# A change to a kernel

A Trainium2 kernel in raw Bass. Each change is traced through the code before it is run; then its result is given, and at the end why.

## The inputs

From the reference program:

~~~python
kernel_name = 'mk_xattn_seq_d1_seqx_r4_0bd340'
~~~

The reference program's inputs, by name, type and shape:

~~~text
x: float32 [8, 112, 256]
ctx_1024: float32 [8, 375, 256]
L0_xattn_W_qkv: float32 [768, 256]
L0_xattn_b_qkv: float32 [768]
L0_xattn_W_o: float32 [256, 256]
L0_xattn_b_o: float32 [256]
L0_xattn_ln_gamma: float32 [256]
L0_xattn_ln_beta: float32 [256]
~~~

## The kernel

This version passes the check below. Parts that the changes do not touch are left out, as marked.

~~~python
from contextlib import ExitStack
import numpy as np
import concourse.bass as bass
from concourse import mybir
F32 = mybir.dt.float32
F32R = mybir.dt.float32r
ACT = mybir.ActivationFunctionType
ALU = mybir.AluOpType
AX_X = mybir.AxisListType.X
B, Q, KV, D, H, DK = 8, 112, 375, 256, 16, 16
EPS = 1e-5
PART = 128
EC = D // PART
NC = 3
KC = KV // NC
KVP = KV + 1
NP = H // 2
NG = H // 4
UNITS = NG * NC
GB = 3
VW = DK + 1
SIDES = 2 * DK
KROW = NP * KVP
Q_STACKS = ((0, 1), (1, 3), (3, 6), (6, B))
NQ = len(Q_STACKS)
HP = NP // 2
SPREAD = PART // SIDES
PRODUCTS = ((0, 0), (0, 1), (1, 0))
AHEAD, V_AHEAD = 3, 2
VR = V_AHEAD + 1
PR = 3 * NC
MR = 3
U_OUT, U_OT, U_BIAS, U_Q, U_CONTEXT = 0, 6, 0, 11, 5
U_K = ((9, 11), (8, 10))
U_V = (2, 3, 4)
HALF = UNITS // 2
NORM_WITH = {3: 0, 4: 1, 5: 2, 6: 3, 7: 5}
U_MT = (8, 7, 6, 6, 6, 6, 5)
EARLY_HEADS = 16
EARLY_JOBS = {1: ("Q", 1, 0), 3: ("Q", 1, 1), 5: ("V", 1, 0), 7: ("V", 1, 1), 9: ("MT", 0, 0), 10: ("V", 1, 2),
              13: ("K", 2, 0), 15: ("K", 2, 1)}
FIRST_JOBS = {1: (("MT", 0, 1),), 5: (("Q", 2, 0),), 6: (("Q", 2, 1),)}
S0_JOBS = [("Q", 0, 0), ("K", 1, 0), ("V", 1, 0), ("MT", 0, 0)]
S1_JOBS = [("Q", 0, 1), ("K", 1, 1), ("V", 1, 1)]
M0_JOBS = [("K", 0, 0), ("V", 0, 0), ("Q", 1, 0), ("K", 2, 0), ("V", 2, 0), ("Q", 2, 0), ("K", 3, 0)]
M1_JOBS = [("K", 0, 1), ("V", 0, 1), ("Q", 1, 1), ("K", 2, 1), ("MT", 0, 1), ("V", 2, 1), ("Q", 2, 1), ("MT", 1), ("K", 3, 1)]
for _i in range(1, B - V_AHEAD):
    if _i == 2:
        M1_JOBS.append(("BIAS",))
    if _i >= 3:
        M1_JOBS.append(("OUT", _i - 3))
    M0_JOBS.append(("V", _i + V_AHEAD, 0))
    M1_JOBS.append(("V", _i + V_AHEAD, 1))
    M0_JOBS.append(("MT", _i + 1))
    M1_JOBS.append(("OT", _i - 1))
    if _i + AHEAD < B:
        M0_JOBS.append(("K", _i + AHEAD, 0))
        M1_JOBS.append(("K", _i + AHEAD, 1))
    if _i in (1, 2):
        M0_JOBS.append(("Q", 3, _i - 1))
M0_JOBS += [("OT", 5), ("MT", 7), ("OT", 6), ("OT_HALF", 0), ("ONT_HALF", 0)]
M1_JOBS += [("OUT", 3), ("ONT", 4), ("OUT", 4), ("OUT", 5), ("ONT", 6), ("OUT", 6), ("OT_HALF", 1), ("ONT_HALF", 1)]
JOBS = (M0_JOBS, M1_JOBS, S0_JOBS, S1_JOBS, [("OUT", B - 1)])
HEADS = (2, 2, 2, 1, 2, 1, 1, 1, 2, 1, 1, 1)
FIRST_HEADS = ((2, 2, 2, 2, 2, 2, 2, 2, 1, 1, 1, 1), (2, 2, 2, 2, 2, 2, 1, 1, 1, 1, 1, 1))
MAX_HEADS = []
for _n in range(B * UNITS):
    _h = MAX_HEADS[-1].stop if MAX_HEADS else EARLY_HEADS
    _i, _u = divmod(_n, UNITS)
    MAX_HEADS.append(range(_h, min(B * H, _h + (FIRST_HEADS[_i] if _i < len(FIRST_HEADS) else HEADS)[_u])))
assert MAX_HEADS[-1].stop == B * H
def build(nc, x_nat, xT, ctxT, wT, woT, b_cols, bv_cols, b_o, gamma, beta, out):
    ctx = ExitStack()
    with ctx:
        def sb(name, shape, dt=F32):
            return ctx.enter_context(nc.sbuf_tensor(name, shape, dt))
        def sem(name):
            return ctx.enter_context(nc.semaphore(name))
# ... lines 79 to 105 left out
        o_raw = [sb(f"o_raw{i}", [PART, NG * Q]) for i in range(2)]
        bv_rows = o_raw[1][:, 0:EC * Q].rearrange("p (e q) -> p e q", e=EC)
        shift_half = [sb(f"shift_half{t}", [NP, 2, Q], F32R) for t in range(2)]
        rden = sb("rden", [Q, H, 1])
        o_norm = [sb(f"o_norm{i}", [Q, H, DK]) for i in range(2)]
        o_normT = [sb(f"o_normT{i}", [PART, EC, Q]) for i in range(2)]
        z = [sb(f"z{i}", [Q, D]) for i in range(2)]
        stats = sb("stats", [Q, 6])
        mv = [sb(f"mv{i}", [Q, 2]) for i in range(2)]
        var_eps = sb("var_eps", [Q, 1])
        minus_half = sb("minus_half", [Q, 1])
        rstd = sb("rstd", [Q, 1])
        yo = [sb(f"yo{i}", [Q, D]) for i in range(2)]
        def bank(name):
            return ctx.enter_context(nc.psum_tensor(name, [PART, 512], F32))
        st_bank = [bank(f"st_bank{i}") for i in range(2)]
        mx_bank = [bank(f"mx_bank{i}") for i in range(MR)]
        pv_bank = bank("pv_bank")
        m_bank = [bank(f"m_bank{i}") for i in range(2)] + st_bank + mx_bank[1:2]
        bqk_in, bv_in, const_in, xb_in = sem("bqk_in"), sem("bv_in"), sem("const_in"), sem("xb_in")
        w_in = [sem(f"w_in{k}") for k in range(3)]
        x_in = [sem(f"x_in{g}") for g in range(NQ)]
        c_in = [sem(f"c_in{i}") for i in range(2)]
        q_in = [[sem(f"q_in{k}_{side}") for side in range(2)] for k in range(NQ)]
        k_in = [[sem(f"k_in{i}_{t}") for t in range(2)] for i in range(3)]
        shift_in = [sem(f"shift_in{i}") for i in range(2)]
        half_in = [sem(f"half_in{t}") for t in range(2)]
        stored = [sem(f"stored{i}") for i in range(2)]
        w_hi, w_lo, wv_lo, x_hi, x_lo = sem("w_hi"), sem("w_lo"), sem("wv_lo"), sem("x_hi"), sem("x_lo")
        c_hi, c_lo, c_pad = sem("c_hi"), sem("c_lo"), sem("c_pad")
        ident_clear, ident_ready = sem("ident_clear"), sem("ident_ready")
# ... lines 137 to 139 left out
        v_ones, bv_ready = sem("v_ones"), sem("bv_ready")
        m_full = [sem(f"m_full{i}") for i in range(len(JOBS))]
        q_hi, q_lo, k_hi, k_lo = sem("q_hi"), sem("q_lo"), sem("k_hi"), sem("k_lo")
        k_taken = sem("k_taken")
        v_ready = sem("v_ready")
        max_full, max_read = sem("max_full"), sem("max_read")
        shift_hi, shift_ready = sem("shift_hi"), sem("shift_ready")
        st_full, exp_done, pv_done = sem("st_full"), sem("exp_done"), sem("pv_done")
        o_raw_ready, rden_ready = sem("o_raw_ready"), sem("rden_ready")
        o_norm_ready, o_normT_ready = sem("o_norm_ready"), sem("o_normT_ready")
        bias_ready, xb_ready = sem("bias_ready"), sem("xb_ready")
        z_ready, stats_ready, mv_ready = sem("z_ready"), sem("stats_ready"), sem("mv_ready")
        half_ready, var_ready = sem("half_ready"), sem("var_ready")
        half_taken, half_norm, half_normT = sem("half_taken"), sem("half_norm"), sem("half_normT")
        last_scaled, last_ready = sem("last_scaled"), sem("last_ready")
        rstd_ready, y_ready, y_scaled, yo_ready = sem("rstd_ready"), sem("y_ready"), sem("y_scaled"), sem("yo_ready")
        W_ORDER = (1, 0, 2)
        WIDE = UNITS * (B - 2) + HALF
        SINGLE = UNITS * (B - 2) + NC
        wide_ring = st_bank + mx_bank[0:1]
        def pv_of(b, g):
            return pv_bank if b < B - 1 or g < NG // 2 else mx_bank[2]
        def st_of(n):
            return st_bank[n % 2] if n < WIDE else wide_ring[(n - WIDE) % len(wide_ring)]
        WARM = 4
        def q_stack_of(b):
            return [b0 <= b < b1 for b0, b1 in Q_STACKS].index(True)
        def m_job(*job):
            m = [job in jobs for jobs in JOBS].index(True)
            return m, JOBS[m].index(job)
        last_read = {
            "Q": lambda k, t: (q_lo, 2 * k + t + 1),
            "K": lambda b, t: (k_lo, 2 * b + t + 1) if b < AHEAD else (k_taken, 2 * (b - AHEAD) + t + 1),
            "V": lambda b, n: (v_ready, 2 * b + n + 1),
            "BIAS": lambda: (bias_ready, 1),
            "MT": lambda b, *half: ((o_normT_ready, NORM_WITH[b] + 1) if b in NORM_WITH else
                                    (shift_ready, half[0] + 1 if b == 0 else b + 2)),
            "OT": lambda b: (o_norm_ready, b + 1),
            "ONT": lambda b: (o_normT_ready, b + 1),
            "OUT": lambda b: (z_ready, b + 1),
            "OT_HALF": lambda k: (half_norm, k + 1),
            "ONT_HALF": lambda k: (half_normT, k + 1),
        }
        def wait_full(eng, *job):
            m, n = m_job(*job)
            eng.wait_ge(m_full[m], n + 1)
            return m_bank[m]
        def q_pair(a):
            return 2 * (a % HP) + a // HP
        def q_parts(k):
            return q_first if k == 0 else q_hl
        def q_width(k):
            return (Q_STACKS[k][1] - Q_STACKS[k][0]) * Q
        def q_rows(k):
            return slice(Q_STACKS[k][0] * Q, Q_STACKS[k][1] * Q)
        def stack_q(queue, k, side):
            n = Q_STACKS[k][1] - Q_STACKS[k][0]
# ... lines 197 to 207 left out
        def stack_shift_half(queue, t, part):
            row = SPREAD * (part + 1) - 1
            to = q_stack[0][row:row + 1, :, :, 0, :].rearrange("p s a q -> p (s a) q")
            queue.dma_start(to[:, t:2 * NP:2, :].bitcast(F32),
                            shift_half[t][:, part, :].bitcast(F32)).then_inc(half_in[t], 16)
        block = ctx.enter_context(nc.Block())
        @block.sync
        def _(sp):
# ... lines 216 to 218 left out
            def load_x(k):
                sp.dma_start(x_raw[:, :, q_rows(k)], xsrc[:, :, q_rows(k)]).then_inc(x_in[k], 16)
            def load_context(b):
                if b >= 2:
                    sp.wait_ge(c_lo, b - 1)
                sp.dma_start(c_raw[b % 2][:, :, 0:KV], csrc[:, :, b, :]).then_inc(c_in[b % 2], 16)
            def load_w(k):
                sp.dma_start(w_raw[:, :, k * D:(k + 1) * D], wsrc[:, :, k * D:(k + 1) * D]).then_inc(w_in[k], 16)
# ... lines 227 to 235 left out
            def stack_k(b, t):
                sp.wait_ge(k_hi, 2 * b + t + 1)
                sp.wait_ge(k_lo, 2 * b + t + 1)
                if b >= 3:
                    sp.wait_ge(st_full, UNITS * (b - 2))
                else:
                    sp.wait_ge(k_ones[b], 1)
# ... lines 243 to 248 left out
            def store(b):
                if b < B - 1:
                    sp.wait_ge(yo_ready, b + 1)
                else:
                    sp.wait_ge(last_ready, 1)
                sp.dma_start(out[b], yo[b % 2][:, :]).then_inc(stored[b % 2], 16)
# ... lines 255 to 267 left out
            def stack_shift(b):
                k = q_stack_of(b)
                to = q_stack[k][:, :, :, b - Q_STACKS[k][0], :].rearrange("p s a q -> p (s a) q")
                for part, ready in enumerate((shift_hi, shift_ready)):
                    sp.wait_ge(ready, b + 2)
                    row = SPREAD * (part + 1) - 1
                    sp.dma_start(to[row:row + 1, :, :].bitcast(F32),
                                 shift[b % 2][:, part, :].bitcast(F32)).then_inc(shift_in[b % 2], 16)
# ... lines 276 to 293 left out
        def _(pool):
# ... lines 295 to 308 left out
            def context_lo(b):
                pool.wait_ge(c_hi, b + 1)
                nc.gpsimd.tensor_tensor(c_hl[b % 2][:, 1, :, :], c_raw[b % 2][:, :, :],
                                        c_hl[b % 2][:, 0, :, :].bitcast(F32), op=ALU.subtract).then_inc(c_lo, 1)
# ... lines 313 to 323 left out
            def clear_q():
                for t in range(2):
                    wait_full(pool, "Q", 3, t)
                for side in range(2):
                    for a in range(NP):
                        last = nc.gpsimd.memset(q_stack[3][:, side, a, :, :].bitcast(F32), 0.0)
                last.then_inc(q_clear[3], 1)
            def subtract_k(b, t):
                pool.wait_ge(k_hi, 2 * b + t + 1)
                nc.gpsimd.tensor_tensor(k_hl[b % 2][:, 1, t, :], k_full[:, t, :], k_hl[b % 2][:, 0, t, :].bitcast(F32),
                                        op=ALU.subtract).then_inc(k_lo, 1)
            def bias_into_x(half):
                pool.wait_ge(bias_ready, 1)
                pool.wait_ge(xb_in, 16)
                for b in range(B // 2 * half, B // 2 * (half + 1)):
                    nc.gpsimd.tensor_tensor(xb[:, b, :], xb[:, b, :], bo_rows[:, :], op=ALU.add).then_inc(xb_ready, 1)
            pool.wait_ge(half_ready, 1)
            def load_rest():
                for tile, source in ((bv, bv_cols), (wo, woT.rearrange("(e p) n -> p e n", p=PART))):
                    pool.dma_start(tile[:], source).then_inc(bv_in, 16)
                for tile, source in ((bo_rows, b_o), (g_rows, gamma), (be_rows, beta)):
                    pool.dma_start(tile[:], source.partition_broadcast(Q)).then_inc(const_in, 16)
                pool.wait_ge(x_lo, NQ)
                pool.dma_start(xb[:, :, :], x_nat.rearrange("b q d -> q b d")).then_inc(xb_in, 16)
            def inverse_deviation(b):
                pool.wait_ge(mv_ready, b + 1)
                if b < B - 1:
                    nc.gpsimd.tensor_scalar(var_eps[:, :], mv[b % 2][:, 1:2], EPS, None,
                                            op0=ALU.add).then_inc(var_ready, 1)
                pool.wait_ge(var_ready, b + 1)
                nc.gpsimd.tensor_tensor(rstd[:, :], var_eps[:, :], minus_half[:, :],
                                        op=ALU.pow).then_inc(rstd_ready, 1)
            def scale_rows(b):
                pool.wait_ge(rstd_ready, b + 1)
                if b >= 2:
                    pool.wait_ge(stored[b % 2], 16 * (b // 2))
                nc.gpsimd.tensor_scalar(yo[b % 2][:, :], z[b % 2][:, :], mv[b % 2][:, 0:1], rstd[:, 0:1],
                                        op0=ALU.subtract, op1=ALU.mult).then_inc(y_ready, 1)
                pool.wait_ge(y_ready, b + 1)
                nc.gpsimd.tensor_tensor(yo[b % 2][:, :], yo[b % 2][:, :], g_rows[:, :],
                                        op=ALU.mult).then_inc(y_scaled, 1)
                pool.wait_ge(y_scaled, b + 1)
                nc.gpsimd.tensor_tensor(yo[b % 2][:, :], yo[b % 2][:, :], be_rows[:, :],
                                        op=ALU.add).then_inc(yo_ready, 1)
# ... lines 368 to 389 left out
        def _(act):
            wsrc = wT.rearrange("(e p) n -> p e n", p=PART)
            def load_w(k):
                act.dma_start(w_raw[:, :, k * D:(k + 1) * D], wsrc[:, :, k * D:(k + 1) * D]).then_inc(w_in[k], 16)
            load_w(1)
            act.dma_start(bqk[:, :], b_cols).then_inc(bqk_in, 16)
            def x_hi_part(k):
                act.wait_ge(x_in[k], 16)
                nc.scalar.copy(x_hl[:, 0, :, q_rows(k)], x_raw[:, :, q_rows(k)]).then_inc(x_hi, 1)
            def w_hi_part(k):
                act.wait_ge(w_in[k], 16)
                nc.scalar.copy(w_hl[0][:, :, k * D:(k + 1) * D], w_raw[:, :, k * D:(k + 1) * D]).then_inc(w_hi, 1)
            def context_hi(b):
                act.wait_ge(c_in[b % 2], 16 * (b // 2 + 1))
                if b < 2:
                    act.wait_ge(c_pad, b + 1)
                else:
                    wait_full(act, "V", b - 2, 1)
                nc.scalar.copy(c_hl[b % 2][:, 0, :, :], c_raw[b % 2][:, :, :]).then_inc(c_hi, 1)
            def q_hi_part(k, t):
                src = wait_full(act, "Q", k, t)
                if k >= 2:
                    for side in range(2):
                        act.wait_ge(q_in[k - 1][side], 48)
                n = Q_STACKS[k][1] - Q_STACKS[k][0]
                nc.scalar.activation(q_parts(k)[:, 0, t, 0:n, :],
                                     src[:, 0:q_width(k)].rearrange("p (b q) -> p b q", b=n),
                                     ACT.Identity,
                                     bias=bqk[:, t:t + 1]).then_inc(q_hi, 1)
            def k_hi_part(b, t):
                src = wait_full(act, "K", b, t)
                if b >= 2:
                    act.wait_ge(k_in[(b - 2) % 3][t], 48 * ((b - 2) // 3 + 1))
                nc.scalar.activation(k_hl[b % 2][:, 0, t, :], src[:, 0:KVP], ACT.Identity,
                                     bias=bqk[:, 2 + t:3 + t]).then_inc(k_hi, 1)
            def take_k(b, t):
                src = wait_full(act, "K", b, t)
                if b > AHEAD:
                    act.wait_ge(k_lo, 2 * (b - 1) + t + 1)
                nc.scalar.activation(k_full[:, t, :], src[:, 0:KVP], ACT.Identity,
                                     bias=bqk[:, 2 + t:3 + t]).then_inc(k_taken, 1)
                act.wait_ge(k_taken, 2 * (b - AHEAD) + t + 1)
                act.wait_ge(k_in[(b - 2) % 3][t], 48 * ((b - 2) // 3 + 1))
                nc.scalar.copy(k_hl[b % 2][:, 0, t, :], k_full[:, t, :]).then_inc(k_hi, 1)
            def v_part(b, n):
                src = wait_full(act, "V", b, n)
                if b >= VR:
                    act.wait_ge(pv_done, NG * (b - VR + 1))
                else:
                    act.wait_ge(v_ones, b + 1)
                c0, chunks = (0, 2) if n == 0 else (2, 1)
                nc.scalar.copy(v_sb[b % VR][0:KC, c0:c0 + chunks, :, 0:DK],
                               src[0:KC, 0:chunks * D].rearrange("p (c h d) -> p c h d", c=chunks, h=H)
                               ).then_inc(v_ready, 1)
# ... lines 444 to 469 left out
                k_hi_part(2, t)
            context_hi(3)
            act.wait_ge(w_lo, 2)
            act.wait_ge(wv_lo, 1)
            def take_o(b):
                act.wait_ge(pv_done, NG * (b + 1))
                if b == 1:
                    wait_full(act, "BIAS")
                if b >= 2:
                    m, n = m_job("OT", b - 2)
                    act.wait_ge(m_full[m], n + 1)
                nc.scalar.copy(o_raw[b % 2][:, :], pv_bank[:, 0:NG * Q]).then_inc(o_raw_ready, 1)
            def take_half(k):
                b = B - 1
                act.wait_ge(pv_done, NG * b + NG // 2 * (k + 1))
                if k == 0:
                    wait_full(act, "OT", b - 2)
                at = slice(NG // 2 * Q * k, NG // 2 * Q * (k + 1))
                nc.scalar.copy(o_raw[b % 2][:, at], pv_of(b, NG // 2 * k)[:, at]).then_inc(half_taken, 1)
            def take_half_t(k):
                src = wait_full(act, "ONT_HALF", k)
                nc.scalar.copy(o_normT[(B - 1) % 2][:, k, :], src[:, 0:Q]).then_inc(half_normT, 1)
            def take_o_norm_t(b, *job):
                src = wait_full(act, *job)
                if job[0] == "MT":
                    act.wait_ge(shift_ready, job[1] + 2)
                nc.scalar.copy(o_normT[b % 2][:, :, :],
                               src[:, 0:EC * Q].rearrange("p (k q) -> p k q", k=EC)).then_inc(o_normT_ready, 1)
            for i in range(B):
                for u in range(UNITS):
                    n = UNITS * i + u
                    act.wait_ge(st_full, n + 1)
                    if n >= PR:
                        act.wait_ge(pv_done, (n - PR) // NC + 1)
                    nc.scalar.activation(
                        p_tile[0:KC, n % PR, :, :],
                        st_of(n)[0:KC, 0:4 * Q].rearrange("p (j q) -> p j q", j=4),
                        ACT.Exp, scale=float(DK) ** -0.5).then_inc(exp_done, 1)
                    if u == 1 and i == 0:
                        act.wait_ge(shift_ready, 2)
# ... lines 510 to 519 left out
                    if u == U_Q and i in (1, 2):
                        q_hi_part(3, i - 1)
                    if u == U_CONTEXT and i + AHEAD + 1 < B:
                        context_hi(i + AHEAD + 1)
                    if i + 1 < B and u == min(U_MT[i] + 1, UNITS - 1):
                        if i + 1 in NORM_WITH:
                            take_o_norm_t(NORM_WITH[i + 1], "MT", i + 1)
                    if u == 3 and i == 6:
                        take_o_norm_t(4, "ONT", 4)
                    if u == 6 and i == B - 1:
                        take_o_norm_t(B - 2, "ONT", B - 2)
                    if u == 9 and i == B - 1:
                        take_half(0)
            take_half_t(0)
            take_half(1)
            take_half_t(1)
        @block.vector
        def _(dve):
            for i in range(2):
                nc.vector.memset(c_raw[i][:, :, KV:KVP], 0.0).then_inc(c_pad, 1)
            nc.vector.memset(v_sb[0][:, :, :, :], 1.0).then_inc(v_ones, 1)
            nc.vector.memset(pv_bank[:, :], 0.0).then_inc(pv_clear, 1)
            def x_lo_part(k):
                dve.wait_ge(x_hi, k + 1)
                at = q_rows(k)
                nc.vector.tensor_tensor(x_hl[:, 1, :, at], x_raw[:, :, at], x_hl[:, 0, :, at].bitcast(F32),
                                        op=ALU.subtract).then_inc(x_lo, 1)
            def w_lo_part(k):
                dve.wait_ge(w_hi, W_ORDER.index(k) + 1)
                at = slice(k * D, (k + 1) * D)
                nc.vector.tensor_tensor(w_hl[1][:, :, at], w_raw[:, :, at], w_hl[0][:, :, at].bitcast(F32),
                                        op=ALU.subtract).then_inc(w_lo, 1)
            def context_lo(b):
                dve.wait_ge(c_hi, b + 1)
                nc.vector.tensor_tensor(c_hl[b % 2][:, 1, :, :], c_raw[b % 2][:, :, :],
                                        c_hl[b % 2][:, 0, :, :].bitcast(F32), op=ALU.subtract).then_inc(c_lo, 1)
            def q_lo_part(k, t):
                m, _ = m_job("Q", k, t)
                dve.wait_ge(q_hi, 2 * k + t + 1)
                n = Q_STACKS[k][1] - Q_STACKS[k][0]
                nc.vector.scalar_tensor_tensor(
                    out=q_parts(k)[:, 1, t, 0:n, :],
                    in0=m_bank[m][:, 0:q_width(k)].rearrange("p (b q) -> p b q", b=n),
                    scalar=bqk[:, t:t + 1], in1=q_parts(k)[:, 0, t, 0:n, :].bitcast(F32),
                    op0=ALU.add, op1=ALU.subtract).then_inc(q_lo, 1)
            def k_lo_part(b, t):
                m, _ = m_job("K", b, t)
                dve.wait_ge(k_hi, 2 * b + t + 1)
                nc.vector.scalar_tensor_tensor(
                    out=k_hl[b % 2][:, 1, t, :], in0=m_bank[m][:, 0:KVP], scalar=bqk[:, 2 + t:3 + t],
                    in1=k_hl[b % 2][:, 0, t, :].bitcast(F32), op0=ALU.add, op1=ALU.subtract).then_inc(k_lo, 1)
            def bias_rows():
                src = wait_full(dve, "BIAS")
                dve.wait_ge(const_in, 48)
                nc.vector.tensor_tensor(bo_rows[:, :], src[0:Q, 0:D], bo_rows[:, :], op=ALU.add).then_inc(bias_ready, 1)
            context_lo(0)
            w_lo_part(1)
# ... lines 577 to 584 left out
            for i in range(1, VR):
                nc.vector.memset(v_sb[i][:, :, :, DK:VW], 1.0).then_inc(v_ones, 1)
            x_lo_part(1)
            for t in range(2):
                k_lo_part(1, t)
            def head_max(n):
                b, h = n // H, n % H
                dve.wait_ge(max_full, n + 1)
                nc.vector.tensor_reduce(mx[b % 2][:, h % 2, q_pair(h // 2):q_pair(h // 2) + 1], mx_bank[n % MR][0:Q, 0:KV],
                                        axis=AX_X, op=ALU.max, negate=True).then_inc(max_read, 1)
            def split_shift(src, to, n):
                nc.vector.tensor_copy(to[:, 0, :], src).then_inc(shift_hi, 1)
                dve.wait_ge(shift_hi, n)
                nc.vector.tensor_tensor(to[:, 1, :], src, to[:, 0, :].bitcast(F32), op=ALU.subtract).then_inc(shift_ready, 1)
            def take_shift_half(t):
                src = wait_full(dve, "MT", 0, t)
                split_shift(src[0:NP, 0:Q], shift_half[t], t + 1)
            def take_shift(b):
                src = wait_full(dve, "MT", b)
                if b >= 3:
                    dve.wait_ge(shift_in[b % 2], 32 * ((b - 1) // 2))
                split_shift(src[0:2 * NP, D:D + Q], shift[b % 2], b + 2)
            def normalise(b):
                src = wait_full(dve, "OT", b)[0:Q, :].rearrange("p (h c) -> p h c", h=H)
                nc.vector.reciprocal(rden[:, :, :], src[:, :, DK:VW]).then_inc(rden_ready, 1)
                dve.wait_ge(rden_ready, b + 1)
                nc.vector.tensor_tensor(o_norm[b % 2][:, :, :], src[:, :, 0:DK],
                                        rden[:, :, :].to_broadcast([Q, H, DK]), op=ALU.mult
                                        ).then_inc(o_norm_ready, 1)
            def layer_norm(b):
                src = wait_full(dve, "OUT", b)
                dve.wait_ge(xb_ready, b + 1)
                if b >= 2:
                    dve.wait_ge(y_ready, b - 1)
                nc.vector.tensor_tensor(z[b % 2][:, :], src[0:Q, D:2 * D], xb[:, b, :], op=ALU.add).then_inc(z_ready, 1)
                dve.wait_ge(z_ready, b + 1)
                nc.vector.bn_stats(stats[:, :], z[b % 2][:, :]).then_inc(stats_ready, 1)
                dve.wait_ge(stats_ready, b + 1)
                nc.vector.bn_aggr(mv[b % 2][:, :], stats[:, :]).then_inc(mv_ready, 1)
            def take_bv():
                dve.wait_ge(bv_in, 32)
                for e in range(EC):
                    last = nc.vector.tensor_copy(bv_rows[:, e, :], bv[:, e:e + 1].to_broadcast([PART, Q]))
                last.then_inc(bv_ready, 1)
            for n in range(EARLY_HEADS):
                head_max(n)
# ... lines 631 to 636 left out
            for i in range(B):
                for u in range(UNITS):
# ... lines 639 to 660 left out
                        normalise(5)
                    if u == 5 and i == 6:
                        layer_norm(4)
                    if u == 4 and i == B - 1:
                        normalise(B - 2)
                    if u == 8 and i == B - 1:
                        layer_norm(B - 2)
                    if u == 8 and i == B - 2:
                        dve.wait_ge(max_read, B * H)
                        nc.vector.memset(mx_bank[2][:, :], 0.0).then_inc(pv_clear, 1)
                    for n in heads[1:]:
                        head_max(n)
            def normalise_half(k):
                src = wait_full(dve, "OT_HALF", k)[0:Q, 0:H // 2 * PART // 4].rearrange("p (h c) -> p h c", h=H // 2)
                at = slice(H // 2 * k, H // 2 * (k + 1))
                nc.vector.reciprocal(rden[:, at, :], src[:, :, DK:VW]).then_inc(rden_ready, 1)
                dve.wait_ge(rden_ready, B + k)
                nc.vector.tensor_tensor(o_norm[(B - 1) % 2][:, at, :], src[:, :, 0:DK],
                                        rden[:, at, :].to_broadcast([Q, H // 2, DK]), op=ALU.mult
                                        ).then_inc(half_norm, 1)
            normalise_half(0)
            normalise_half(1)
            b = B - 1
            last = wait_full(dve, "OUT", b)[0:Q, D:2 * D]
            nc.vector.bn_stats(stats[:, :], last).then_inc(stats_ready, 1)
            dve.wait_ge(stats_ready, b + 1)
            dve.wait_ge(y_ready, b - 1)
            nc.vector.bn_aggr(mv[b % 2][:, :], stats[:, :]).then_inc(mv_ready, 1)
            dve.wait_ge(mv_ready, b + 1)
            dve.wait_ge(rstd_ready, b)
            nc.vector.tensor_scalar(var_eps[:, :], mv[b % 2][:, 1:2], EPS, None, op0=ALU.add).then_inc(var_ready, 1)
            dve.wait_ge(const_in, 48)
            dve.wait_ge(stored[b % 2], 16 * (b // 2))
            nc.vector.scalar_tensor_tensor(out=yo[b % 2][:, :], in0=last, scalar=mv[b % 2][:, 0:1],
                                           in1=g_rows[:, :], op0=ALU.subtract, op1=ALU.mult).then_inc(last_scaled, 1)
            dve.wait_ge(last_scaled, 1)
            dve.wait_ge(rstd_ready, B)
            nc.vector.scalar_tensor_tensor(out=yo[b % 2][:, :], in0=yo[b % 2][:, :], scalar=rstd[:, 0:1],
                                           in1=be_rows[:, :], op0=ALU.mult, op1=ALU.add).then_inc(last_ready, 1)
        @block.tensor
        def _(pe):
            def claim(*job):
                m, n = m_job(*job)
                if n >= 1:
                    kind, *at = JOBS[m][n - 1]
                    done, count = last_read[kind](*at)
                    pe.wait_ge(done, count)
                return m_bank[m], m_full[m]
            def project(dst, lhs, rhs, hi, rhs_lo, lhs_lo):
                for k, ((a, c), parts) in enumerate(zip(PRODUCTS, (hi, (rhs_lo,), (lhs_lo,)))):
                    for semaphore, count in parts:
                        pe.wait_ge(semaphore, count)
                    for e in range(EC):
                        last = nc.tensor.matmul(dst, lhs(a, e), rhs(c, e), start=(k + e == 0),
                                                stop=(k == len(PRODUCTS) - 1 and e == EC - 1))
                return last
            def w_split(k):
                return W_ORDER.index(k) + 1
            def q_project(k, t):
                dst, full = claim("Q", k, t)
                project(dst[:, 0:q_width(k)], lambda a, e: w_hl[a][:, e, t * PART:(t + 1) * PART],
                        lambda a, e: x_hl[:, a, e, q_rows(k)],
                        ((x_hi, k + 1), (w_hi, w_split(0))), (x_lo, k + 1), (w_lo, w_split(0))).then_inc(full, 1)
            def k_project(b, t):
                dst, full = claim("K", b, t)
                project(dst[:, 0:KVP], lambda a, e: w_hl[a][:, e, D + t * PART:D + (t + 1) * PART],
                        lambda a, e: c_hl[b % 2][:, a, e, :],
                        ((c_hi, b + 1), (w_hi, w_split(1))), (c_lo, b + 1), (w_lo, w_split(1))).then_inc(full, 1)
            def v_project(b, c):
                if c != 1:
                    claim("V", b, c // 2)
                m, _ = m_job("V", b, c // 2)
                last = project(m_bank[m][0:KC, (c % 2) * D:(c % 2 + 1) * D],
                               lambda a, e: c_hl[b % 2][:, a, e, c * KC:(c + 1) * KC],
                               lambda a, e: w_hl[a][:, e, 2 * D:3 * D],
                               ((c_hi, b + 1), (w_hi, w_split(2))), (wv_lo, 1), (c_lo, b + 1))
                if c != 0:
                    last.then_inc(m_full[m], 1)
            def scores_for_max(n):
                b, h = n // H, n % H
                if h % (H // 2) == 0:
                    pe.wait_ge(k_in[b % 3][h // (H // 2)], 48 * (b // 3 + 1))
                k = q_stack_of(b)
                if h < 2 and b == Q_STACKS[k][0]:
                    pe.wait_ge(q_in[k][h], 48)
                if n >= MR:
                    pe.wait_ge(max_read, n - MR + 1)
                side = h % 2
                nc.tensor.matmul(mx_bank[n % MR][0:Q, 0:KVP],
                                 q_stack[k][:, side, q_pair(h // 2), b - Q_STACKS[k][0], :],
                                 k_stack[b % 3][:, h // 2, :], start=True, stop=True).then_inc(max_full, 1)
            def transpose_max_half(t):
                dst, full = claim("MT", 0, t)
                pe.wait_ge(max_read, H // 2 * (t + 1))
                nc.tensor.transpose(dst[0:NP, 0:Q], mx[0][:, :, :].rearrange("q s a -> q (s a)")[:, t:2 * NP:2],
                                    ident[0:Q, 0:Q]).then_inc(full, 1)
            def transpose_max(b):
                dst, full = claim("MT", b)
                pe.wait_ge(max_read, H * (b + 1))
                if b in NORM_WITH:
                    norm_columns(dst, NORM_WITH[b])
                nc.tensor.transpose(dst[0:2 * NP, D:D + Q], mx[b % 2][:, :, :].rearrange("q s a -> q (s a)"),
                                    ident[0:Q, 0:Q]).then_inc(full, 1)
            def shifted_scores(i, u):
                n, g, c = UNITS * i + u, u // NC, u % NC
                qk = q_stack_of(i)
                if i == 0 and u % HALF == 0:
                    pe.wait_ge(half_in[u // HALF], 32)
                if i >= 1 and u == 0:
                    pe.wait_ge(shift_in[i % 2], 32 * ((i + 1) // 2))
                if n < WIDE + 2:
                    if n >= 2:
                        pe.wait_ge(exp_done, n - 1)
                elif n < WIDE + len(wide_ring):
                    pe.wait_ge(max_read, B * H)
                else:
                    pe.wait_ge(exp_done, n - len(wide_ring) + 1)
                for k in range(2):
                    last = nc.tensor.matmul(st_of(n)[0:KC, k * 2 * Q:(k + 1) * 2 * Q],
                                            k_stack[i % 3][:, 2 * g + k, c * KC:(c + 1) * KC],
                                            q_stack[qk][:, :, q_pair(2 * g + k), i - Q_STACKS[qk][0], :], start=True, stop=True)
                last.then_inc(st_full, 1)
            def values(b, g, chunks=range(NC)):
                pe.wait_ge(exp_done, UNITS * b + NC * g + chunks[-1] + 1)
                if g == 0 and chunks[0] == 0:
                    pe.wait_ge(v_ready, 2 * b + 2)
                    if b >= 1:
                        pe.wait_ge(o_raw_ready, b)
                if b == B - 1 and g == NG // 2:
                    pe.wait_ge(pv_clear, 2)
                for c in chunks:
                    for j in range(4):
                        last = nc.tensor.matmul(pv_of(b, g)[32 * j:32 * j + VW, g * Q:(g + 1) * Q],
                                                v_sb[b % VR][0:KC, c, 4 * g + j, :],
                                                p_tile[0:KC, (UNITS * b + NC * g + c) % PR, j, :],
                                                start=(c == 0), stop=(c == NC - 1))
                if chunks[-1] == NC - 1:
                    last.then_inc(pv_done, 1)
            def transpose_o(b):
                dst, full = claim("OT", b)
                pe.wait_ge(o_raw_ready, b + 1)
                for g in range(NG):
                    last = nc.tensor.transpose(dst[0:Q, g * PART:(g + 1) * PART],
                                               o_raw[b % 2][:, g * Q:(g + 1) * Q], ident[:, :])
                last.then_inc(full, 1)
            def norm_columns(dst, b):
                pe.wait_ge(o_norm_ready, b + 1)
                flat = o_norm[b % 2][:, :, :].rearrange("q h d -> q (h d)")
                for k in range(EC):
                    last = nc.tensor.transpose(dst[:, k * Q:(k + 1) * Q], flat[:, k * PART:(k + 1) * PART],
                                               ident[0:Q, 0:Q])
                return last
            def transpose_o_norm(b):
                dst, full = claim("ONT", b)
                norm_columns(dst, b).then_inc(full, 1)
            def out_project(b):
                dst, full = claim("OUT", b)
                pe.wait_ge(o_normT_ready, b + 1)
                for k in range(EC):
                    last = nc.tensor.matmul(dst[0:Q, D:2 * D], o_normT[b % 2][:, k, :], wo[:, k, :],
                                            start=(k == 0), stop=(k == EC - 1))
                last.then_inc(full, 1)
            def transpose_half(k):
                dst, full = claim("OT_HALF", k)
                pe.wait_ge(half_taken, k + 1)
                for g in range(2):
                    at = (NG // 2 * k + g) * Q
                    last = nc.tensor.transpose(dst[0:Q, g * PART:(g + 1) * PART], o_raw[(B - 1) % 2][:, at:at + Q],
                                               ident[:, :])
                last.then_inc(full, 1)
            def residual():
                dst, _ = claim("OUT", B - 1)
                pe.wait_ge(max_read, B * H)
                pe.wait_ge(xb_ready, B)
                nc.tensor.matmul(dst[0:Q, D:2 * D], ident[0:Q, 0:Q], xb[:, B - 1, :], start=True, stop=False)
            def transpose_norm_half(k):
                dst, full = claim("ONT_HALF", k)
                pe.wait_ge(half_norm, k + 1)
                flat = o_norm[(B - 1) % 2][:, :, :].rearrange("q h d -> q (h d)")
                nc.tensor.transpose(dst[:, 0:Q], flat[:, k * PART:(k + 1) * PART], ident[0:Q, 0:Q]).then_inc(full, 1)
            def out_half(k):
                pe.wait_ge(half_normT, k + 1)
                m, _ = m_job("OUT", B - 1)
                last = nc.tensor.matmul(m_bank[m][0:Q, D:2 * D], o_normT[(B - 1) % 2][:, k, :], wo[:, k, :],
                                        start=False, stop=(k == 1))
                if k == 1:
                    last.then_inc(m_full[m], 1)
            def bias_of_values():
                pe.wait_ge(bv_ready, 1)
                dst, full = claim("BIAS")
                for e in range(EC):
                    last = nc.tensor.matmul(dst[0:Q, 0:D], bv_rows[:, e, :], wo[:, e, :], start=(e == 0),
                                            stop=(e == EC - 1))
                last.then_inc(full, 1)
            pe.wait_ge(v_ones, 1)
            flat = v_sb[0][:, :, :, :].rearrange("p c h d -> p (c h d)")
            for _ in range(WARM):
# ... lines 858 to 867 left out
            for n in range(EARLY_HEADS):
                scores_for_max(n)
                if n in EARLY_JOBS:
                    kind, *at = EARLY_JOBS[n]
                    if n == 9:
                        pe.wait_ge(ident_ready, 1)
                    projects[kind](*at)
            pe.wait_ge(v_ready, 4)
            pe.wait_ge(pv_clear, 1)
            for i in range(B):
                for u in range(UNITS):
                    n = UNITS * i + u
                    heads = MAX_HEADS[n]
                    shifted_scores(i, u)
                    for h in heads[:1]:
                        scores_for_max(h)
                    if i == B - 1 and u in (5, 8, 11):
                        values(i, u // NC - 1)
                    elif n >= SINGLE and u % NC == 1 + (n > WIDE) and not (i == B - 1 and u > 2):
                        values(*divmod(n // NC - 1, NG))
                    elif n < SINGLE and u % HALF == 1 and n > 2:
                        for group in (n // NC - 2, n // NC - 1):
                            values(*divmod(group, NG))
                    if i == 0:
                        for kind, *at in FIRST_JOBS.get(u, ()):
                            projects[kind](*at)
                    if u == U_BIAS and i == 2:
                        bias_of_values()
                    if u == U_OUT and i >= 3:
                        out_project(i - 3 if i < B - 1 else B - 3)
                    if u == 2 and i == 6:
                        transpose_o_norm(4)
# ... lines 900 to 902 left out
                        out_project(4)
                    if i + 1 < B and u == U_MT[i]:
                        transpose_max(i + 1)
                    if u == U_OT and 1 <= i <= 5:
                        transpose_o(i - 1)
                    if u == 4 and i == B - 1:
                        transpose_o(B - 2)
                    if u == 6 and i == B - 1:
                        transpose_o_norm(B - 2)
                    if u == 8 and i == B - 1:
                        out_project(B - 2)
                    if u == UNITS - 1 and i == B - 1:
                        transpose_half(0)
                        residual()
                    if i + V_AHEAD < B and u in U_V:
                        v_project(i + V_AHEAD, U_V.index(u))
                    if i + AHEAD < B and u in U_K[min(i, 1)]:
                        k_project(i + AHEAD, U_K[min(i, 1)].index(u))
                    if u == U_Q and i in (1, 2):
                        q_project(3, i - 1)
                    for h in heads[1:]:
                        scores_for_max(h)
            values(B - 1, NG - 1, range(NC - 1))
            values(B - 1, NG - 1, range(NC - 1, NC))
            transpose_norm_half(0)
            out_half(0)
            transpose_half(1)
            transpose_norm_half(1)
            out_half(1)
def by_stack(a):
    rest = a.shape[1:]
    return a.reshape(2, 4, 2, DK, *rest).transpose(0, 2, 3, 1, *range(4, 4 + len(rest))).reshape(D, *rest)
def kernel(x, ctx_1024, L0_xattn_W_qkv, L0_xattn_b_qkv, L0_xattn_W_o, L0_xattn_b_o, L0_xattn_ln_gamma,
           L0_xattn_ln_beta):
    import concourse.bacc as bacc
    from concourse.bass_utils import run_bass_kernel_spmd
    x, ctx_1024, w, b, w_o = (np.asarray(a) for a in (x, ctx_1024, L0_xattn_W_qkv, L0_xattn_b_qkv, L0_xattn_W_o))
    w_rows = np.concatenate([by_stack(w[0:D]), by_stack(w[D:2 * D]), w[2 * D:]])
    b_qk = np.concatenate([by_stack(b[0:D]), by_stack(b[D:2 * D])])
# ... lines 942 to 955 left out
    args = [nc.dram_tensor(name, a.shape, mybir.dt.from_np(a.dtype), kind="ExternalInput").ap()
            for name, a in arrays.items()]
    out = nc.dram_tensor("out", (B, Q, D), F32, kind="ExternalOutput").ap()
# ... lines 959 to 961 left out
~~~

## The check

Each version is built for the chip and then run in the instruction-level simulator with its race detector on. The run must end, and the outputs must be finite and agree with the reference within bounds. A version can fail by a data race, a semaphore race, a deadlock, NaN or inf, wrong values, a read of memory that it has not written, or a refusal by the build. The simulator fills memory that was never written with NaN and refuses most reads of bytes that still belong to an earlier tile. The race detector takes semaphore waits and drains, with what follows from them, as order. Queue order serves between TensorE's matmuls and transposes, except in the row-tile case below; on another engine it does not order a compute instruction's write after an earlier compute instruction's read, whatever the distance. It also counts as data races, when nothing orders them, two engines on one PSUM bank and 32-partition quadrant, reads included; two matmuls from different row tiles of one tiling mode into one bank and quadrant; and two Pool instructions in which different Q7 cores both read or both write the same 16 partitions, the cores being counted from each operand's start partition. A wait on an engine's compute instruction covers its earlier compute instructions. Most reads of SBUF or PSUM bytes last written under another tensor's name are refused, padding included.

## Change 1, to the kernel above

~~~diff
--- before.py
+++ after.py
@@ -58,9 +58,11 @@
         M1_JOBS.append(("K", _i + AHEAD, 1))
     if _i in (1, 2):
         M0_JOBS.append(("Q", 3, _i - 1))
-M0_JOBS += [("OT", 5), ("MT", 7), ("OT", 6), ("OT_HALF", 0), ("ONT_HALF", 0)]
-M1_JOBS += [("OUT", 3), ("ONT", 4), ("OUT", 4), ("OUT", 5), ("ONT", 6), ("OUT", 6), ("OT_HALF", 1), ("ONT_HALF", 1)]
-JOBS = (M0_JOBS, M1_JOBS, S0_JOBS, S1_JOBS, [("OUT", B - 1)])
+M0_JOBS += [("OT", 5), ("MT", 7), ("OT", 6), ("OT_LAST", 0), ("OT_LAST", 2)]
+M1_JOBS += [("OUT", 3), ("ONT", 4), ("OUT", 4), ("OUT", 5), ("ONT", 6), ("OUT", 6), ("OUT", B - 1)]
+S0_JOBS += [("ONT_HALF", 0), ("ONT_HALF", 1)]
+S1_JOBS.append(("OT_LAST", 1))
+JOBS = (M0_JOBS, M1_JOBS, S0_JOBS, S1_JOBS)
 HEADS = (2, 2, 2, 1, 2, 1, 1, 1, 2, 1, 1, 1)
 FIRST_HEADS = ((2, 2, 2, 2, 2, 2, 2, 2, 1, 1, 1, 1), (2, 2, 2, 2, 2, 2, 1, 1, 1, 1, 1, 1))
 MAX_HEADS = []
@@ -121,7 +123,7 @@
         st_bank = [bank(f"st_bank{i}") for i in range(2)]
         mx_bank = [bank(f"mx_bank{i}") for i in range(MR)]
         pv_bank = bank("pv_bank")
-        m_bank = [bank(f"m_bank{i}") for i in range(2)] + st_bank + mx_bank[1:2]
+        m_bank = [bank(f"m_bank{i}") for i in range(2)] + st_bank
         bqk_in, bv_in, const_in, xb_in = sem("bqk_in"), sem("bv_in"), sem("const_in"), sem("xb_in")
         w_in = [sem(f"w_in{k}") for k in range(3)]
         x_in = [sem(f"x_in{g}") for g in range(NQ)]
@@ -150,15 +152,21 @@
         bias_ready, xb_ready = sem("bias_ready"), sem("xb_ready")
         z_ready, stats_ready, mv_ready = sem("z_ready"), sem("stats_ready"), sem("mv_ready")
         half_ready, var_ready = sem("half_ready"), sem("var_ready")
-        half_taken, half_norm, half_normT = sem("half_taken"), sem("half_norm"), sem("half_normT")
+        last_taken = [sem(f"last_taken{k}") for k in range(3)]
+        last_norm, half_normT = sem("last_norm"), sem("half_normT")
         last_scaled, last_ready = sem("last_scaled"), sem("last_ready")
         rstd_ready, y_ready, y_scaled, yo_ready = sem("rstd_ready"), sem("y_ready"), sem("y_scaled"), sem("yo_ready")
         W_ORDER = (1, 0, 2)
-        WIDE = UNITS * (B - 2) + HALF
+        WIDE = UNITS * (B - 2) + 4
+        LATE = WIDE + 2
         SINGLE = UNITS * (B - 2) + NC
-        wide_ring = st_bank + mx_bank[0:1]
+        wide_ring = st_bank + mx_bank[0:2]
+        LAST = (slice(0, 2), slice(2, 3), slice(3, 4))
         def pv_of(b, g):
-            return pv_bank if b < B - 1 or g < NG // 2 else mx_bank[2]
+            return pv_bank if b < B - 1 or g != NG // 2 else mx_bank[2]
+        def take_last(copy, k):
+            at = slice(LAST[k].start * Q, LAST[k].stop * Q)
+            copy(o_raw[(B - 1) % 2][:, at], pv_of(B - 1, LAST[k].start)[:, at]).then_inc(last_taken[k], 1)
         def st_of(n):
             return st_bank[n % 2] if n < WIDE else wide_ring[(n - WIDE) % len(wide_ring)]
         WARM = 4
@@ -177,7 +185,7 @@
             "OT": lambda b: (o_norm_ready, b + 1),
             "ONT": lambda b: (o_normT_ready, b + 1),
             "OUT": lambda b: (z_ready, b + 1),
-            "OT_HALF": lambda k: (half_norm, k + 1),
+            "OT_LAST": lambda k: (last_norm, k + 1),
             "ONT_HALF": lambda k: (half_normT, k + 1),
         }
         def wait_full(eng, *job):
@@ -479,13 +487,10 @@
                     m, n = m_job("OT", b - 2)
                     act.wait_ge(m_full[m], n + 1)
                 nc.scalar.copy(o_raw[b % 2][:, :], pv_bank[:, 0:NG * Q]).then_inc(o_raw_ready, 1)
-            def take_half(k):
-                b = B - 1
-                act.wait_ge(pv_done, NG * b + NG // 2 * (k + 1))
-                if k == 0:
-                    wait_full(act, "OT", b - 2)
-                at = slice(NG // 2 * Q * k, NG // 2 * Q * (k + 1))
-                nc.scalar.copy(o_raw[b % 2][:, at], pv_of(b, NG // 2 * k)[:, at]).then_inc(half_taken, 1)
+            def take_first_half():
+                act.wait_ge(pv_done, NG * (B - 1) + LAST[0].stop)
+                wait_full(act, "OT", B - 3)
+                take_last(nc.scalar.copy, 0)
             def take_half_t(k):
                 src = wait_full(act, "ONT_HALF", k)
                 nc.scalar.copy(o_normT[(B - 1) % 2][:, k, :], src[:, 0:Q]).then_inc(half_normT, 1)
@@ -529,9 +534,10 @@
                     if u == 6 and i == B - 1:
                         take_o_norm_t(B - 2, "ONT", B - 2)
                     if u == 9 and i == B - 1:
-                        take_half(0)
+                        take_first_half()
+            act.wait_ge(pv_done, NG * B)
+            take_last(nc.scalar.copy, 2)
             take_half_t(0)
-            take_half(1)
             take_half_t(1)
         @block.vector
         def _(dve):
@@ -670,16 +676,20 @@
                         nc.vector.memset(mx_bank[2][:, :], 0.0).then_inc(pv_clear, 1)
                     for n in heads[1:]:
                         head_max(n)
-            def normalise_half(k):
-                src = wait_full(dve, "OT_HALF", k)[0:Q, 0:H // 2 * PART // 4].rearrange("p (h c) -> p h c", h=H // 2)
-                at = slice(H // 2 * k, H // 2 * (k + 1))
+            def normalise_last(k):
+                g0, n = LAST[k].start, LAST[k].stop - LAST[k].start
+                src = wait_full(dve, "OT_LAST", k)[0:Q, 0:n * PART].rearrange("p (h c) -> p h c", h=4 * n)
+                at = slice(4 * g0, 4 * (g0 + n))
                 nc.vector.reciprocal(rden[:, at, :], src[:, :, DK:VW]).then_inc(rden_ready, 1)
                 dve.wait_ge(rden_ready, B + k)
                 nc.vector.tensor_tensor(o_norm[(B - 1) % 2][:, at, :], src[:, :, 0:DK],
-                                        rden[:, at, :].to_broadcast([Q, H // 2, DK]), op=ALU.mult
-                                        ).then_inc(half_norm, 1)
-            normalise_half(0)
-            normalise_half(1)
+                                        rden[:, at, :].to_broadcast([Q, 4 * n, DK]), op=ALU.mult
+                                        ).then_inc(last_norm, 1)
+            dve.wait_ge(pv_done, NG * (B - 1) + LAST[1].stop)
+            wait_full(dve, "OT", B - 3)
+            take_last(nc.vector.tensor_copy, 1)
+            for k in range(3):
+                normalise_last(k)
             b = B - 1
             last = wait_full(dve, "OUT", b)[0:Q, D:2 * D]
             nc.vector.bn_stats(stats[:, :], last).then_inc(stats_ready, 1)
@@ -788,6 +798,8 @@
                         pe.wait_ge(o_raw_ready, b)
                 if b == B - 1 and g == NG // 2:
                     pe.wait_ge(pv_clear, 2)
+                if b == B - 1 and g == NG - 1:
+                    pe.wait_ge(last_taken[0], 1)
                 for c in chunks:
                     for j in range(4):
                         last = nc.tensor.matmul(pv_of(b, g)[32 * j:32 * j + VW, g * Q:(g + 1) * Q],
@@ -820,22 +832,24 @@
                     last = nc.tensor.matmul(dst[0:Q, D:2 * D], o_normT[b % 2][:, k, :], wo[:, k, :],
                                             start=(k == 0), stop=(k == EC - 1))
                 last.then_inc(full, 1)
-            def transpose_half(k):
-                dst, full = claim("OT_HALF", k)
-                pe.wait_ge(half_taken, k + 1)
-                for g in range(2):
-                    at = (NG // 2 * k + g) * Q
-                    last = nc.tensor.transpose(dst[0:Q, g * PART:(g + 1) * PART], o_raw[(B - 1) % 2][:, at:at + Q],
+            def transpose_last(k):
+                dst, full = claim("OT_LAST", k)
+                pe.wait_ge(last_taken[k], 1)
+                if k == 1:
+                    pe.wait_ge(exp_done, UNITS * B - 2)
+                for g in range(LAST[k].start, LAST[k].stop):
+                    at = (g - LAST[k].start) * PART
+                    last = nc.tensor.transpose(dst[0:Q, at:at + PART], o_raw[(B - 1) % 2][:, g * Q:(g + 1) * Q],
                                                ident[:, :])
                 last.then_inc(full, 1)
             def residual():
                 dst, _ = claim("OUT", B - 1)
-                pe.wait_ge(max_read, B * H)
                 pe.wait_ge(xb_ready, B)
                 nc.tensor.matmul(dst[0:Q, D:2 * D], ident[0:Q, 0:Q], xb[:, B - 1, :], start=True, stop=False)
             def transpose_norm_half(k):
                 dst, full = claim("ONT_HALF", k)
-                pe.wait_ge(half_norm, k + 1)
+                pe.wait_ge(last_norm, (1, 3)[k])
+                pe.wait_ge(exp_done, UNITS * B - 3)
                 flat = o_norm[(B - 1) % 2][:, :, :].rearrange("q h d -> q (h d)")
                 nc.tensor.transpose(dst[:, 0:Q], flat[:, k * PART:(k + 1) * PART], ident[0:Q, 0:Q]).then_inc(full, 1)
             def out_half(k):
@@ -879,11 +893,13 @@
                     n = UNITS * i + u
                     heads = MAX_HEADS[n]
                     shifted_scores(i, u)
+                    if u == UNITS - 1 and i == B - 1:
+                        residual()
                     for h in heads[:1]:
                         scores_for_max(h)
                     if i == B - 1 and u in (5, 8, 11):
                         values(i, u // NC - 1)
-                    elif n >= SINGLE and u % NC == 1 + (n > WIDE) and not (i == B - 1 and u > 2):
+                    elif n >= SINGLE and u % NC == 1 + (n > LATE) and not (i == B - 1 and u > 2):
                         values(*divmod(n // NC - 1, NG))
                     elif n < SINGLE and u % HALF == 1 and n > 2:
                         for group in (n // NC - 2, n // NC - 1):
@@ -912,8 +928,7 @@
                     if u == 8 and i == B - 1:
                         out_project(B - 2)
                     if u == UNITS - 1 and i == B - 1:
-                        transpose_half(0)
-                        residual()
+                        transpose_last(0)
                     if i + V_AHEAD < B and u in U_V:
                         v_project(i + V_AHEAD, U_V.index(u))
                     if i + AHEAD < B and u in U_K[min(i, 1)]:
@@ -923,10 +938,11 @@
                     for h in heads[1:]:
                         scores_for_max(h)
             values(B - 1, NG - 1, range(NC - 1))
+            transpose_last(1)
             values(B - 1, NG - 1, range(NC - 1, NC))
             transpose_norm_half(0)
+            transpose_last(2)
             out_half(0)
-            transpose_half(1)
             transpose_norm_half(1)
             out_half(1)
 def by_stack(a):
~~~

### Trace

1. The hunks, in order.
- Job lists: M0 ends with OT_LAST 0 and 2; M1 ends with OUT 7; S0 (`st_bank[0]`) gains ONT_HALF 0 and 1; S1 (`st_bank[1]`) gains OT_LAST 1; the fifth list goes.
- `m_bank` drops `mx_bank[1:2]`.
- Semaphores `last_taken[0..2]` and `last_norm` replace `half_taken` and `half_norm`. WIDE goes from 78 to 76, LATE = 78, `wide_ring` grows from 3 to 4 banks with `mx_bank[1]`. `pv_of` gives `mx_bank[2]` only to g = 2 of batch 7. `take_last` is new.
- `last_read` maps OT_LAST to `last_norm`.
- ScalarE: `take_first_half` at u = 9, `take_last(…, 2)` after the loop.
- VectorE: `take_last(…, 1)`, three `normalise_last`.
- `values`: group 3 of batch 7 waits `last_taken[0]`.
- `transpose_last`; `residual` loses its `max_read` wait; `transpose_norm_half` gains `last_norm` and `exp_done` waits.
- `residual` moves directly behind `shifted_scores(7, 11)`; the `values` test uses LATE.
- Tail order on TensorE changes.

2. Ring of score banks. n = 76 and 77 go to st0 and st1, as `n % 2` did, and `exp_done >= n - 1` covers exp n − 2 on the same bank. n = 78 goes to mx0 and n = 79 to mx1, each behind `pe.wait_ge(max_read, B * H)`. From n = 80 the wait is `exp_done >= n - 3`, which covers exp n − 4, the earlier user of that bank. n = 92..95 use st0, st1, mx0, mx1.

3. Can `max_read` reach 128 before n = 78? The heads start at 16. Batch 0 adds 20 (36), batch 1 adds 18 (54), HEADS sums to 17, so batches 2 to 5 bring 122. Batch 6: u = 0 gives 122–123, u = 1 gives 124–125, u = 2 gives 126–127. All are issued by n = 74, before n = 78 in TensorE order, and `transpose_max(7)` at n = 77 already waits for 128. The mx banks are free when the ring takes them.

4. The `values` schedule. `n > LATE` is `n > 78`, the value `n > WIDE` had, so the calls keep their units. The `p_tile` wait for n = 95 is `pv_done >= (95 - 9)//3 + 1 = 29`, group (7, 0), issued at u = 5. Unchanged.

5. `pv_bank` in batch 7. Groups 0, 1 write it (`pv_done` 29, 30). `take_first_half` waits `pv_done >= 30` and reads columns 0:224. Group 2 writes `mx_bank[2]` at 224:336. Group 3 writes `pv_bank` 336:448 behind `last_taken[0]`, so it does not meet the ScalarE read. ScalarE then waits `pv_done >= 32` and reads 336:448. VectorE reads `mx_bank[2]` at `pv_done >= 31`, after the last matmul into it. Partitions 17..31 of each quadrant hold the memset zeros in both banks. Each chunk-0 matmul has `start`, and nothing else writes `pv_bank` between chunks 1 and 2.

6. `o_raw[1]`. The earlier reader is OT 5. ScalarE and VectorE both have `wait_full(…, "OT", B - 3)`; `take_last(…, 2)` comes after that wait on the ScalarE sequencer. The three column ranges are disjoint. Each `transpose_last(k)` waits `last_taken[k]`, one incrementer each.

7. `transpose_last` banks. k = 0: M0, claim after OT 6 waits `o_norm_ready >= 7`, as before. k = 2: M0, claim waits `last_norm >= 1`, the read of OT_LAST 0. k = 1: st1, last score n = 93, needs `exp_done >= 94 = UNITS * B - 2`, which is the wait written. Its claim on ("V", 1, 1) is long met.

8. ONT_HALF on st0. Last score n = 92 needs 93 = `UNITS * B - 3`. ONT_HALF 1 claims `half_normT >= 1`. Half 0 needs heads 0..7 (`last_norm` 1), half 1 heads 8..15 (`last_norm` 3). `rden_ready` stands at 7 after normalise 0..6, so `B + k` gives 8, 9, 10. Shapes: n = 2 gives 256 columns as 8 heads of 32; n = 1 gives 128 as 4 heads. `o_normT[1]` was last read by OUT 5, earlier on TensorE than the transposes ScalarE waits for.

9. `residual` now writes `m_bank[1]` and its claim has n ≥ 1 with OUT 6 before it: `pe.wait_ge(z_ready, 7)`. `z_ready` 7 comes from `layer_norm(B - 2)` at VectorE i = 7, u = 8. That needs `out_project(6)` (TensorE u = 8, earlier than u = 11) and `dve.wait_ge(y_ready, b - 1)` = 5, Pool's `scale_rows(4)`. The claim closes the bank conflict with the VectorE read. No other job writes M1 afterwards, so the written-bits set by `residual` stand for `out_half(0)` and `(1)`. The dropped `max_read` wait guarded mx1, which `residual` no longer uses.

10. Does the `z_ready` wait close a cycle? VectorE before `layer_norm(6)` needs OT 6 (TensorE u = 4) and OUT 6 (u = 8). `out_project(6)` waits `o_normT_ready >= 7` from ScalarE u = 6, which waits ONT 6 from TensorE u = 6. None of this needs TensorE past u = 11. The Pool schedule (368–389), the VectorE loop head (639–660), ScalarE 510–519 and TensorE 900–902 are left out. For batch 4 the printed Pool functions `inverse_deviation` and `scale_rows` wait on `mv_ready`, `stored` and their own semaphores, and `y_ready` 5 belongs to batch 4.

11. Tail order. TensorE: scores 95, residual, values(7, 2) with `exp_done >= 93`, `transpose_last(0)`. ScalarE: exp 93, `take_first_half` (pv 30 from u = 8), exp 94, exp 95 (scores issued before residual). TensorE values(7, 3, chunks 0–1) needs `exp_done >= 95` and `last_taken[0]`. `transpose_last(1)` needs VectorE's take, which needs pv 31 and follows `layer_norm(6)`. Chunk 2 needs 96 and gives pv 32. `transpose_norm_half(0)` needs `normalise_last(0)`. `transpose_last(2)` needs ScalarE's take at pv 32, which precedes `take_half_t(0)`. `out_half(0)` gets `half_normT` 1. `normalise_last(1)` and `(2)` give 3. Every wait has its producer earlier in some queue.

12. Longer ring against ScalarE extras. TensorE may run four units ahead from n = 80, earlier at 76 unchanged. The wait at 78 and 79 has no `exp_done` term; mx0 and mx1 had only `head_max` readers, covered. `p_tile` is guarded on ScalarE independently. The `mx_bank[2]` memset follows `max_read >= 128` and is outside the ring.

13. Concurrent bank use in the tail: VectorE reads mx2, M0, st1, M0, M1; ScalarE reads mx1 (exp 95), `pv_bank`, st0. The sets are disjoint, and each TensorE write is behind its claim. The Trainium skill, page "PSUM — Partial Sum Buffer", counts two engines on one bank and quadrant as a collision, reads included; none arises. The `rden` write in `normalise_last(1)` touches heads 8..11, last read by `normalise(6)`; its wait on OT_LAST 1 follows the TensorE claim on `o_norm_ready >= 7`, so it is ordered. `o_norm[1]` was last read by the MT 7 transposes, earlier on TensorE. `m_full` shrinks to 4 and two semaphores are added net of one, a small change.

14. No printed line yields a fault. The riskiest new accesses are `transpose_last(1)` into st1, closed by `pe.wait_ge(exp_done, UNITS * B - 2)`, and `residual` into M1, closed by the claim's `z_ready >= 7`. The left-out lines remain the residual uncertainty. The version is expected to pass.

Verdict before the run: it passes the check (chance of passing: 85 in 100).

### Result

The version passed the check. It also gave the right result on a Trainium2 chip.

## Why change 1 passed

A near version failed with a data race:

~~~text
PsumBankConflict: PSUM bank conflict (core 0): Activation READ(pv_bank) and the earlier PE WRITE(pv_bank) both use PSUM bank 5, partitions 0-31, and nothing orders them: the earlier instruction is PE instruction #998 and engine Activation is only synchronized with PE instructions through #989.
Prior Instruction I-2990 :  PE Matmult out=[dt.float32@pv_bank_set+336:[[512, 17], [1, 112]]] in=[dt.float32@pw_set+896:[[4032, 125], [1, 112]], dt.float32@v_sb0_set+748:[[816, 125], [1, 17]]] start_tensor_calc=False stop_tensor_calc=True tile_size=(128, 32) tile_position=(0, 0) 
[cut]
~~~

From that version to this one:

~~~diff
--- before.py
+++ after.py
@@ -159,4 +159,5 @@
         W_ORDER = (1, 0, 2)
         WIDE = UNITS * (B - 2) + 4
+        LATE = WIDE + 2
         SINGLE = UNITS * (B - 2) + NC
         wide_ring = st_bank + mx_bank[0:2]
@@ -899,5 +900,5 @@
                     if i == B - 1 and u in (5, 8, 11):
                         values(i, u // NC - 1)
-                    elif n >= SINGLE and u % NC == 1 + (n > WIDE) and not (i == B - 1 and u > 2):
+                    elif n >= SINGLE and u % NC == 1 + (n > LATE) and not (i == B - 1 and u > 2):
                         values(*divmod(n // NC - 1, NG))
                     elif n < SINGLE and u % HALF == 1 and n > 2:
~~~

The most fragile place is the schedule of `values`. The change lowers WIDE from 78 to 76, and the test `u % NC == 1 + (n > WIDE)` used the same constant. `LATE = WIDE + 2` keeps that threshold at 78.

With it, n = 76 (u = 4) issues group (6, 0), `n // NC - 1` = 24, and n = 77 does not qualify. In the near version `n > 76` also holds at n = 77 (u = 5, `u % NC` = 2), and 77 // 3 − 1 is again 24. The group runs twice and `pv_done` gains an extra increment.

From then on every `pv_done` count is met one group early. `act.wait_ge(pv_done, NG * (b + 1))` in `take_o(6)` passes at 28 after group (6, 2). The message fits: the unordered write is at offset 336 = 3·112 in `pv_bank`, group 3, from `v_sb0`, and 6 % VR = 0. The reader is likely `take_o(6)`; the message does not name it and its call is not printed.

The rule comes from the code: the waits assume one increment per group. The Trainium skill, "PSUM — Partial Sum Buffer", states that two engines on one bank and quadrant raise a collision; no run of the near version on a chip is shown.

The trace in hindsight. Step 4 decided it: it saw that `n > LATE` is `n > 78`, the old `n > WIDE`. It did not run n = 76 and 77 by hand, so the double issue that the line prevents went unstated.

Step 13 is unclear in "two semaphores are added net of one": four are added (`last_taken` ×3, `last_norm`), and `half_taken`, `half_norm` and one `m_full` go, net one. Step 13 also overstates "each TensorE write is behind its claim": `values` takes no claim, so group (7, 3) is ordered by `last_taken[0]`, and the first tail transposes into st0 and st1 are ordered by their `exp_done` waits.

Steps 8 to 11 rested on left-out Pool and VectorE lines (the calls of `normalise`, `scale_rows`, loop order); step 10 named them. The pass settles that doubt: no cycle closes through `residual`'s `z_ready >= 7` wait.

To carry over. When a change moves a constant such as WIDE, list every other test that reads it. For a unit test that triggers a counted job, run the trips around the old and new threshold to confirm that each group is issued exactly once.
